# A change to a kernel

A Trainium2 kernel in raw Bass. Each change is traced through the code before it is run; then its result is given, and at the end why.

## The inputs

From the reference program:

~~~python
kernel_name = 'mk_perceiver_d2_seqx_r2_29f6d4'
~~~

The reference program's inputs, by name, type and shape:

~~~text
x: float32 [8, 64, 512]
ctx_1024: float32 [8, 1601, 512]
L0_xattn_W: float32 [512, 512]
L0_xattn_b: float32 [512]
L0_attn_time_decay: float32 [512]
L0_attn_time_first: float32 [512]
L0_attn_time_mix_k: float32 [512]
L0_attn_time_mix_v: float32 [512]
L0_attn_time_mix_r: float32 [512]
L0_attn_Wk: float32 [512, 512]
L0_attn_Wv: float32 [512, 512]
L0_attn_Wr: float32 [512, 512]
L0_attn_Wo: float32 [512, 512]
L0_ffn_controller: float32 [512, 16, 4]
L0_ffn_f1: float32 [512, 16, 4, 64]
L0_ffn_f2: float32 [16, 4, 64, 512]
L0_ffn_bias: float32 [16, 4, 64]
L1_xattn_Wq: float32 [512, 512]
L1_xattn_Wk: float32 [512, 512]
L1_xattn_Wv: float32 [512, 512]
L1_xattn_Wp: float32 [512, 512]
L1_xattn_bp: float32 [512]
L1_attn_Wq: float32 [512, 512]
L1_attn_Wk: float32 [512, 512]
L1_attn_Wv: float32 [512, 512]
L1_attn_Wo: float32 [512, 512]
L1_ffn_weight_q: int8 [512, 512]
L1_ffn_weight_scale: float32 [512]
L1_ffn_bias: float32 [512]
~~~

## The kernel

This version passes the check below. Parts that the changes do not touch are left out, as marked.

~~~python
from contextlib import ExitStack
import concourse.bass as bass
from concourse import mybir
ALU = mybir.AluOpType
ACT = mybir.ActivationFunctionType
AX = mybir.AxisListType
F32 = mybir.dt.float32
BF16 = mybir.dt.bfloat16
P = 128
B, T, D = 8, 64, 512
NC = D // P
NT = B * T // P
# ... lines 13 to 19 left out
NE, ES, ESZ = 16, 4, 64
E = NE * ES
EP = E // 2
G = B * T // NE
LN_EPS = 1e-5
# ... lines 25 to 34 left out
PIECE_TILE = (0, 4, 8, 10, KT_N)
# ... lines 36 to 44 left out
def projections():
    jobs = []
# ... lines 47 to 52 left out
def attention(jobs):
    jobs = list(jobs)
# ... lines 55 to 71 left out
def numbered(steps, first=0):
    jobs = [x for x in steps if x[0] not in "soh"]
# ... lines 74 to 78 left out
def at4(steps, b):
    if steps is FIRST4:
        return AT_FIRST4, 0
    return (AT_LAST4 if steps is LAST4 else AT_BATCH4), b * N_BATCH4 + N_FIRST4
def mid_jobs():
    jobs = []
# ... lines 85 to 100 stand in the diff
        add(f"sel{tt}", 4, "da")
# ... lines 102 to 112 stand in the diff
    add("y5", 4, "d")
    add("xqt", 4, "da")
    add("y6", 4, "d")
    return jobs
JOBS = mid_jobs()
JOB = {(name, i): n for n, (name, i, _) in enumerate(JOBS)}
MID = 4
def build(nc, x, ctx_, W0, vecs, Wk, Wv, Wr, Wo, ctrl, f1, f2, Wq4, Wk4, Wv4,
# ... lines 121 to 123 left out
    def natural(w):
        return w.rearrange("(ec p) d -> p ec d", p=P)
    with ExitStack() as es:
# ... lines 127 to 131 left out
        def sem(name):
            if name not in sems:
                sems[name] = es.enter_context(nc.semaphore(name))
            return sems[name]
# ... lines 136 to 138 left out
        R3 = sb("R3", [P, 4, NC, D])
        LT = sb("LT", [P, NC, B * T])
        Z = sb("Z", [P, 2, NC * D])
        X = sb("X", [P, NT, D])
        LN = sb("LN", [P, NT, D])
# ... lines 144 to 147 left out
        mv2 = sb("mv2", [P, NT, 2])
        var = sb("var", [P, NT])
        sd = sb("sd", [P, NT])
        rstd = sb("rstd", [P, NT])
# ... lines 152 to 158 left out
        ewk = sb("ewk", [P, 3 * NC])
# ... lines 160 to 167 left out
        def view(a, n, *dims):
            v = R[:, a:a + n]
            if len(dims) == 2:
                return v.rearrange("p (a b) -> p a b", b=dims[1])
            if len(dims) == 3:
                return v.rearrange("p (a b c) -> p a b c", b=dims[1], c=dims[2])
            return v
# ... lines 175 to 184 left out
        def inc(ins, name, by=1):
            return ins.then_inc(sem(name), by)
        def bank(name, i):
            return BK[JOB[name, i] % MID]
        def filled(name, i):
            j = JOB[name, i]
            return sem(f"mid_full{j % MID}"), j // MID + 1
        def readout(name, i):
            j = JOB[name, i]
            return sem(f"mid_read{j % MID}"), j // MID + 1
# ... lines 195 to 199 left out
        def transposes(pe, name, i, blocks):
            bk = open_bank(pe, name, i)
            for k, (src, rows, cols) in enumerate(blocks):
                last = pe.transpose(bk[0:cols, k * P:k * P + rows], src, ident[0:rows, 0:rows])
            last.then_inc(filled(name, i)[0], 1)
        def product(pe, name, i, lhs, rhs, n=512, rows=P):
            bk = open_bank(pe, name, i)
            for k in range(NC):
                last = pe.matmul(bk[0:rows, 0:n], lhs(k), rhs(k), start=k == 0, stop=k == NC - 1)
            last.then_inc(filled(name, i)[0], 1)
        def evacuate(eng, me, name, dst):
            for j, (n, i, who) in enumerate(JOBS):
                if n == name and who == me:
                    eng.wait_ge(*filled(name, i))
                    o, src = dst(i)
                    ins = eng.tensor_copy(o, src) if me == "d" else eng.copy(o, src)
                    ins.then_inc(readout(name, i)[0], 1)
        def all_read(pe, name, n):
            for i in range(n):
                pe.wait_ge(*readout(name, i))
        def b4(bk):
            return bk[:, :].rearrange("p (a b) -> p a b", b=P)
        mixed = [view(8192 + k * 2048, 2048, NC, D) for k in range(3)]
        ek = view(8192 + 3 * 2048, 2048, NC, D)
# ... lines 224 to 229 stand in the diff
        f2s = view(16384, 16384, EP, D)
        logit = Z[0:E, 0, 0:512]
        permt = Z[0:E, 0, 512:1024]
        permn = Z[:, 0, 1024:1024 + NT * E].rearrange("p (a e) -> p a e", e=E)
        permx = Z[:, 0, 1280:1280 + 512].rearrange("p (a k) -> p a k", k=32)
        permb = Z[:, 1, :].rearrange("p (a e g) -> p a e g", a=NT, g=8)
        inner = Z[:, 1, :].rearrange("p (a k) -> p a k", k=2 * G)
        sel = R3.rearrange("p a c n -> p (a c n)").rearrange("p (c e g) -> p c e g", c=NC, g=G)
        intert = view(0, 8192, NC, G, E)
        intern = view(8192, 8192, G // 2, D)
        MP = M + 1
        KW = NC * MP
        batch4 = KW + CTXW
        keys = [view(u * batch4, KW, NC, MP) for u in range(2)]
        vals = [view(u * batch4 + KW, CTXW, KT_N, D) for u in range(2)]
        free4 = 2 * batch4
        low = [R[:, free4 + k * 2048:free4 + (k + 1) * 2048] for k in range(2)]
        wraw = R3[:, 0], R3[:, 2]
        low_r = [float32r(f"low{k}", free4 + k * 2048) for k in range(2)]
        high_r = [float32r("high0", free4 + 4096), float32r("high1", LT_AT)]
        wlow = [float32r(f"wlow{w}", R3_AT + 2 * w * 2048).rearrange("p (c n) -> p c n", n=D) for w in range(2)]
        whigh = [float32r(f"whigh{w}", R3_AT + (2 * w + 1) * 2048).rearrange("p (c n) -> p c n", n=D) for w in range(2)]
        wq4 = view(batch4 + KW, 2048, NC, D)
        wp4 = view(8704, 2048, NC, D)
        qt = Z[:, 0].rearrange("p (c t) -> p c t", t=B * T)
        ot = qt
        p4 = Z[:, 1, 0:M]
        on = Z[:, 1, M + 1:M + 1 + 256].rearrange("p (a n) -> p a n", n=HD)
        bprow = Z[:, 1, 0:D]
        lnw = LN.rearrange("p a d -> p (a d)")
# ... lines 260 to 277 left out
        xq = view(4096, 2048, NT, D)
        wsrow = R3[:, 3, 0]
        bqrow = R3[:, 3, 1]
        y6 = view(6144, 2048, NT, D)
        block = es.enter_context(nc.Block())
        w0n, w0t = R3[:, 0], Z[:, 0].rearrange("p (a b) -> p a b", b=D)
        ext = R3[:, 1]
        gt = LT
# ... lines 286 to 295 stand in the diff
            for u in range(2):
                for w in range(2):
                    load_context(cn[u][w], 2 * u + w, f"cn{u}{w}_in")
            sp.wait_ge(*filled("g", 3))
            sp.wait_ge(*filled("exb", 0))
            for w, wt in enumerate((Wk, Wv, Wr, Wo)):
                inc(sp.dma_start(bt[w], natural(wt)), f"b{w}_in", 16)
            with sp.Fori(1, B // 4) as i:
                for u in range(2):
                    sp.wait_ge(sem("pv1"), 2 * i - 1 + u)
                    for w in range(2):
                        load_context(cn[u][w], 4 * i + 2 * u + w, f"cn{u}{w}_in")
            def store():
                inc(sp.dma_start(out, X[:, :, :]), "stored", 16)
                sp.wait_ge(sem("stored"), 16)
            if upto == 1:
                sp.wait_ge(sem("o1_read"), NT + 1)
                return store()
            sp.wait_ge(sem("pv1"), NT)
            inc(sp.dma_start(f2s, f2.rearrange("e s f d -> (e s f) d").rearrange("(q p) d -> p q d", p=P)), "f2_in", 16)
            inc(sp.dma_start(CW[:, :, :], ctrl.rearrange("d e s -> d (e s)").rearrange("(c p) n -> p c n", p=P)), "cw_in", 16)
# ... lines 317 to 323 stand in the diff
                for q in range(4):
                    sp.wait_ge(sem(f"f1_in{q}"), 16)
                sp.wait_ge(sem("cw_in"), 32)
                sp.wait_ge(sem("f2_in"), 16)
                sp.wait_ge(*readout("y2", 3))
                return store()
            if upto == 3:
                sp.wait_ge(*readout("y3", 3))
                return store()
            sp.wait_ge(*filled("inner", 3))
            inc(sp.dma_start(wraw[0], natural(Wk4)), "wk4_in", 16)
            inc(sp.dma_start(wraw[1], natural(Wv4)), "wv4_in", 16)
            sp.wait_ge(*filled("inter", 15))
# ... lines 337 to 346 left out
            def load_batch(b):
                for c in range(KC):
                    if c >= 2:
                        projected(b, c - 2)
                    elif not (isinstance(b, int) and b == 0):
                        projected(b - 1, c + 2)
                    load_chunk(b, c)
            load_batch(0)
            load_batch(1)
            with sp.Fori(2, B) as b:
                load_batch(b)
            sp.wait_ge(sem("pv4"), B - 1)
            inc(sp.dma_start(wp4, natural(Wp4)), "wp4_in", 16)
            for w, wt in enumerate((Wq5, Wk5, Wv5, Wo5)):
                inc(sp.dma_start(dt[w], natural(wt)), f"d{w}_in", 16)
            inc(sp.dma_start(wq32, natural(wq)), "wq_in", 16)
            if upto == 4:
                sp.wait_ge(sem("wq_in"), 16)
                for w in range(4):
                    sp.wait_ge(sem(f"d{w}_in"), 16)
                sp.wait_ge(*readout("y4", 3))
                return store()
            sp.wait_ge(*filled("y4", 3))
            inc(sp.dma_start(wsrow, ws.unsqueeze(0).to_broadcast([P, D])), "row_in", 16)
            inc(sp.dma_start(bqrow, bq.unsqueeze(0).to_broadcast([P, D])), "row_in", 16)
            if upto == 5:
                sp.wait_ge(sem("wq_in"), 16)
                sp.wait_ge(sem("row_in"), 32)
                sp.wait_ge(*readout("y5", 3))
# ... lines 376 to 381 left out
        def _(pool):
# ... lines 383 to 386 left out
            for i in range(4):
                pool.wait_ge(*readout("g", i))
            inc(pool.tensor_copy(GP[:, :, :], gt[:, :, 0:P]), "gp")
            with pool.Fori(1, NT) as p:
                pool.wait_ge(sem("s1"), 4 * p + 2)
# ... lines 392 to 397 stand in the diff
                                   base=0, pattern=[[-16, 8]], channel_multiplier=1), "gmask")
            pool.wait_ge(sem("gmask"), 2)
            inc(pool.affine_select(out=gmask[:, :], in_=gmask[:, :], compare_op=ALU.is_ge, fill=0.0,
# ... lines 401 to 403 left out
            def spread_queries(dst, src):
                for j in range(4):
                    rows = slice(32 * j, 32 * j + 32)
# ... lines 407 to 415 left out
            for i in range(4):
                pool.wait_ge(*readout("q4", i))
            pool.wait_ge(*filled("ln3", 3))
# ... lines 419 to 427 left out
            pool.wait_ge(sem("qb"), B)
            for i in range(4):
                pool.wait_ge(*readout("q5", i))
# ... lines 431 to 433 left out
            with pool.Fori(0, 2) as g:
                pool.wait_ge(sem("s5"), 4 * g + 4)
                for w in range(4):
# ... lines 437 to 465 stand in the diff
                    if JOBS[JOB[f"sel{tt}", c]][2] == me:
                        eng.wait_ge(*filled(f"sel{tt}", c))
                        copy(sel[:, c, :, tt * 8:(tt + 1) * 8],
                             bank(f"sel{tt}", c)[:, :].rearrange("p (e g) -> p e g", g=8)
                             ).then_inc(readout(f"sel{tt}", c)[0], 1)
        def inter_dst(n):
            q, c = n // 4, n % 4
            return (intert[:, c, :, 16 * q:16 * q + 16],
                    bank("inter", n)[:, :].rearrange("p (e g) -> p g e", g=G))
        def steps4(eng, run):
            run(FIRST4, None, None)
            run(BATCH4, 0, 0)
            with eng.Fori(0, B // 2 - 1) as i:
                for u in (1, 0):
                    run(BATCH4, 2 * i + 2 - u, u)
            run(LAST4, B - 1, 1)
# ... lines 482 to 488 stand in the diff
                product(pe, "ex", ec, lambda k: w0t[:, k, ec * P:(ec + 1) * P], lambda k: LT[:, k, :])
            for i in range(4):
                pe.wait_ge(*readout("ex", i))
            pe.wait_ge(sem("w0_in"), 16)
            for dc in range(NC):
                product(pe, "g", dc, lambda k: w0n[:, k, dc * P:(dc + 1) * P], lambda k: ext[:, k, :])
            pe.wait_ge(sem("v_in"), 16)
            bk = open_bank(pe, "exb", 0)
# ... lines 497 to 500 left out
            last.then_inc(filled("exb", 0)[0], 1)
            for i in range(4):
                pe.wait_ge(*readout("g", i))
            pe.wait_ge(*readout("exb", 0))
            inc(pe.nop(), "s1", 2)
            with pe.Fori(0, B // 4) as i:
                for u in range(2):
                    p = 2 * i + u
                    def ctx_transposes(c):
                        for t in chunk_tiles(c):
                            n = tile_keys(t)
                            for w in range(2):
                                if c == 0 and t == 0:
                                    pe.wait_ge(sem(f"cn{u}{w}_in"), 32 * i + 32)
# ... lines 515 to 555 left out
                    inc(last, "pv1")
            if upto == 1:
                return
# ... lines 559 to 577 stand in the diff
            for k in range(NC):
                last = pe.matmul(bk[0:E, :], CW[:, k, :], LT[:, k, :], start=k == 0, stop=k == NC - 1)
            last.then_inc(filled("logit", 0)[0], 1)
            pe.wait_ge(sem("permt"), 1)
            transposes(pe, "permt", 0, [(permt[:, tt * P:(tt + 1) * P], E, P) for tt in range(NT)])
            for tt in range(NT):
                pe.wait_ge(sem("permb"), tt + 1)
                for c in range(NC):
                    bk = open_bank(pe, f"sel{tt}", c)
                    pe.matmul(bk[:, :], LN[:, tt, c * P:(c + 1) * P], permb[:, tt, :, :], start=True,
                              stop=True).then_inc(filled(f"sel{tt}", c)[0], 1)
            for tt in range(NT):
                all_read(pe, f"sel{tt}", NC)
            for q in range(4):
                pe.wait_ge(sem(f"f1_in{q}"), 16)
# ... lines 593 to 601 stand in the diff
                pe.wait_ge(*readout("inner", q))
# ... lines 603 to 617 stand in the diff
                for i in range(4):
# ... lines 619 to 627 stand in the diff
                product(pe, "q4", ec, lambda k: wq4[:, k, ec * P:(ec + 1) * P], lambda k: LT[:, k, :])
            for i in range(4):
                pe.wait_ge(*readout("q4", i))
# ... lines 631 to 641 left out
            def run4(steps, b, u):
# ... lines 643 to 650 left out
                for kind, x in steps:
                    job = kind, x
                    if kind == "k":
                        c, ec = x
# ... lines 655 to 657 left out
                        bk = bank4(job)
                        last = three_products(bk[:, 0:n], 0, slice(ec * P, (ec + 1) * P), c, slice(0, n), True)
                        done4(job, last)
                    elif kind == "v":
                        n, c = min(P, MP - x * P), piece_of(x)
                        bk, first = bank4(job), (x - PIECE_TILE[c]) * P
# ... lines 664 to 674 left out
                    elif kind == "pt":
                        pr, g = x
                        pe.wait_ge(sem("e4"), 32 * b + 4 * pr + g + 5)
                        bk = bank4(job)
# ... lines 679 to 683 left out
                    elif kind == "o":
                        if x == 0:
                            pe.wait_ge(sem("on4"), 2 * b + 2)
                        for t in range(KT_N):
# ... lines 688 to 691 left out
                            for r in range(2):
                                rows = slice(r * T, (r + 1) * T)
# ... lines 694 to 697 left out
                    elif kind == "ot":
# ... lines 699 to 701 left out
                                                on[:, 4 * x:4 * x + 4, :].rearrange("p a c -> p (a c)"), ident[:, :]))
            steps4(pe, run4)
            pe.wait_ge(sem("wp4_in"), 16)
# ... lines 705 to 715 stand in the diff
            for w, name in enumerate(("q5", "k5")):
                for ec in range(NC):
                    product(pe, name, ec, lambda k: dt[w][:, k, ec * P:(ec + 1) * P], lambda k: LT[:, k, :])
            for b in range(B):
                product(pe, "v5", b, lambda k: LT[:, k, b * T:(b + 1) * T], lambda k: dt[2][:, k, :], rows=T)
# ... lines 721 to 750 left out
            for i in range(2):
                pe.wait_ge(sem(f"pt5_read{i}"), B // 2 + 1)
            pe.wait_ge(sem("ot5_read"), B + 1)
# ... lines 754 to 761 left out
            for tt in range(NT):
                pe.wait_ge(*readout("xqt", tt))
# ... lines 764 to 772 stand in the diff
                dve.tensor_scalar(ext[:, i, :], bank("ex", i)[:, :], col["b0"][:, i:i + 1], None,
                                  ALU.add).then_inc(readout("ex", i)[0], 1)
            evacuate(dve, "d", "g", lambda i: (gt[:, i, :], bank("g", i)[:, :]))
            evacuate(dve, "d", "exb", lambda i: (exb[:, :], bank("exb", 0)[:, 0:NT]))
# ... lines 777 to 779 left out
            with dve.Fori(0, B // 4) as i:
                for u in range(2):
# ... lines 782 to 801 left out
                    for g in (0, 2):
                        dve.wait_ge(sem("pt1_full0"), 2 * p + g // 2 + 1)
                        last = dve.tensor_copy(pt1[:, 4 * g:4 * g + 4, :], b4(BK[2]))
                        inc(last, "pt1_read0")
                    dve.wait_ge(sem("e1"), p + 2)
                    inc(dve.reciprocal(rinv[:, 0:1], rs[:, 0:1]), "ri1")
                    dve.wait_ge(sem("ri1"), p + 1)
                    dve.wait_ge(sem("pv1"), p + 1)
                    xp = X[:, bass.ds(p, 1), :].rearrange("p a d -> p (a d)")
                    inc(dve.scalar_tensor_tensor(out=xp, in0=SC[:, 1536:2048], scalar=rinv[:, 0:1], in1=xp,
# ... lines 812 to 829 stand in the diff
                for c in range(NC):
# ... lines 831 to 870 stand in the diff
                              ALU.add).then_inc(readout("logit", 0)[0], 1)
            dve.wait_ge(*readout("logit", 0))
            lg = logit.rearrange("p (g t) -> p g t", t=NE)
            inc(dve.tensor_reduce(gmx[:, :], lg, AX.X, ALU.max), "gmx")
            dve.wait_ge(sem("gmx"), 1)
            inc(dve.tensor_tensor(permt.rearrange("p (g t) -> p g t", t=NE), lg,
                                  gmx[:, :].unsqueeze(2).to_broadcast([E, G, NE]), ALU.is_equal), "permt")
# ... lines 878 to 883 left out
            dve.wait_ge(*readout("permt", 0))
# ... lines 885 to 889 left out
            dve.wait_ge(*filled("sel3", 3))
            inc(dve.memset(inner, 0.0), "inner0")
            dve.wait_ge(sem("inner0"), 1)
            for q in range(4):
                dve.wait_ge(*filled("inner", q))
                pairs = bank("inner", q)[:, :].rearrange("p (j g) -> p j g", g=64)
                for r in range(2):
                    rows = slice(64 * r, 64 * r + 64)
                    dst = inner[rows, 8 * q:8 * q + 8, 32 * r:32 * r + 32]
                    inc(dve.tensor_tensor(dst, pairs[rows, :, 32 * r:32 * r + 32],
                                          fbias[rows, 8 * q:8 * q + 8].unsqueeze(2).to_broadcast([64, 8, G]),
                                          ALU.add), "inner_b")
                dve.wait_ge(sem("inner_b"), 2 * q + 2)
                dst = inner[:, 8 * q:8 * q + 8, :]
# ... lines 904 to 918 stand in the diff
            evacuate(dve, "d", "q4", lambda i: (qt[:, i, :], bank("q4", i)[:, :]))
            for n in range(RING4):
                inc(dve.nop(), f"read4_{n}", 1 + (n < SKIP4))
            inc(dve.nop(), "on4", 2)
            def run4(steps, b, u):
                at, before = at4(steps, b)
                nxt, nu = (0, 0) if steps is FIRST4 else (b + 1, 1 - u)
                def copied(x, dst, src):
# ... lines 927 to 934 left out
                for kind, x in steps:
                    if kind == "k":
                        c, ec = x
# ... lines 938 to 951 left out
                    elif kind == "o" and x == HP - 1:
# ... lines 953 to 958 left out
                        for r in range(2):
                            rows = slice(64 * r, 64 * r + 64)
                            inc(dve.tensor_tensor(on[rows, :, :], BK[3][rows, :].rearrange("p (a n) -> p a n", n=64)
                                                  [:, :, 32 * r:32 * r + 32],
                                                  rinv[rows, :].unsqueeze(2).to_broadcast([64, HP, HD]), ALU.mult), "on4")
                    elif kind == "ot":
                        copied((kind, x), ot[:, 2 * x:2 * x + 2, bass.ds(b * T, T)],
# ... lines 966 to 977 stand in the diff
            dve.wait_ge(sem("causal"), 3)
            with dve.Fori(0, 2) as g:
# ... lines 980 to 997 left out
                for w in range(4):
                    dve.wait_ge(sem("ri5"), 4 * g + w + 1)
                    dve.wait_ge(sem("pv5"), 4 * g + w + 1)
                    for r in range(2):
                        rows = slice(64 * r, 64 * r + 64)
                        inc(dve.tensor_tensor(on5[rows, w, :].rearrange("p (a n) -> p a n", n=HD),
                                              SC[rows, w * 512:(w + 1) * 512].rearrange("p (a n) -> p a n", n=64)
# ... lines 1005 to 1018 stand in the diff
                inc(dve.tensor_reduce(mx[:, tt:tt + 1], LN[:, tt, :], AX.X, ALU.max, apply_absolute_value=True), "amax")
            dve.wait_ge(sem("amax"), 4)
            inc(dve.tensor_scalar(mx[:, 4:8], mx[:, 0:4], Q_EPS, 1.0 / 127.0, ALU.max, ALU.mult), "xs")
            dve.wait_ge(sem("xs"), 1)
            inc(dve.reciprocal(nb[:, 0:4], mx[:, 4:8]), "xs")
# ... lines 1024 to 1034 left out
            evacuate(dve, "d", "xqt", lambda tt: (xqt[:, :, tt * P:(tt + 1) * P], b4(bank("xqt", tt))))
            for tt in range(NT):
                dve.wait_ge(*filled("y6", tt))
                dve.scalar_tensor_tensor(out=y6[:, tt, :], in0=bank("y6", tt)[:, :], scalar=mx[:, 4 + tt:5 + tt],
                                         in1=wsrow, op0=ALU.mult, op1=ALU.mult).then_inc(readout("y6", tt)[0], 1)
                dve.wait_ge(*readout("y6", tt))
                dve.wait_ge(sem("xbq"), tt + 1)
# ... lines 1042 to 1049 stand in the diff
                act.activation(ext[:, i, :], bank("ex", i)[:, :], ACT.Identity,
                               bias=col["b0"][:, i:i + 1]).then_inc(readout("ex", i)[0], 1)
            evacuate(act, "a", "g", lambda i: (gt[:, i, :], bank("g", i)[:, :]))
# ... lines 1053 to 1055 left out
            with act.Fori(0, B // 4) as i:
                for u in range(2):
# ... lines 1058 to 1069 left out
                    act.wait_ge(sem("pt1_full1"), 2 * p + 1)
                    inc(act.copy(pt1[:, 4:8, :], b4(BK[3])), "pt1_read1")
                    act.wait_ge(sem("pt1_full1"), 2 * p + 2)
# ... lines 1073 to 1084 stand in the diff
            for w in range(3):
                for c in range(NC):
# ... lines 1087 to 1120 stand in the diff
                at, before = at4(steps, b)
                nxt = 0 if steps is FIRST4 else b + 1
                def split_high(c):
                    n = NC * piece_n(c, 1)
                    act.wait_ge(sem(f"chunk_in{c % 2}"), 16 * (KC // 2 * nxt + c // 2 + 1))
                    inc(act.copy(high_r[c % 2][:, 0:n], low[c % 2][:, 0:n]), "high")
# ... lines 1127 to 1132 left out
                for kind, x in steps:
# ... lines 1134 to 1137 left out
                    elif kind == "pt":
# ... lines 1139 to 1142 left out
                        last = act.copy(pt4[g][:, 0:full, :], b4(BK[n])[:, 0:full, :])
                        if g == KC - 1:
                            last = act.copy(pt4[g][0:MR, full, :], BK[n][0:MR, full * P:(full + 1) * P])
                        inc(last, f"read4_{n}")
# ... lines 1147 to 1156 stand in the diff
            inc(act.nop(), "pt5_read0")
            inc(act.nop(), "pt5_read1")
            inc(act.nop(), "ot5_read")
            with act.Fori(0, 2) as g:
# ... lines 1161 to 1163 left out
                for w in range(4):
                    act.wait_ge(sem(f"pt5_full{w % 2}"), 2 * g + w // 2 + 1)
                    pairs = pt5[0:T, w, :, :].rearrange("p (a r) n -> p a r n", r=2)
                    for r in range(2):
                        last = act.copy(pairs[:, :, r, :], b4(BK[1 + w % 2])[r * T:(r + 1) * T, :, :])
                    inc(last, f"pt5_read{w % 2}")
                for w in range(4):
                    act.wait_ge(sem("ot5_full"), 4 * g + w + 1)
                    inc(act.copy(ot[:, :, bass.ds((4 * g + w) * T, T)],
# ... lines 1173 to 1179 stand in the diff
            "L0_attn_time_mix_r", "L0_ffn_bias"]
def laid_out(inputs):
    import numpy as np
    ctx = inputs["ctx_1024"]
    padded = np.concatenate([ctx, np.zeros((B, M % 2, D), ctx.dtype)], axis=1)
    pieces = [padded[:, PIECE_TILE[c] * P:][:, :piece_n(c, 1)] for c in range(KC)]
    ctx_t = np.concatenate([c.reshape(B, -1, NC, P).transpose(0, 3, 2, 1).reshape(B, P, -1) for c in pieces], axis=2)
# ... lines 1187 to 1204 left out
def kernel(**inputs):
# ... lines 1206 to 1210 left out
    for name, a in laid_out({name: np.asarray(a) for name, a in inputs.items()}).items():
        arrays[f"in_{name}"] = a
        args.append(nc.dram_tensor(f"in_{name}", a.shape, mybir.dt.from_np(a.dtype), kind="ExternalInput").ap())
    args.append(nc.dram_tensor("out_0", (B, T, D), F32, kind="ExternalOutput").ap())
# ... lines 1215 to 1217 left out
~~~

## The check

Each version is built for the chip and then run in the instruction-level simulator with its race detector on. The run must end, and the outputs must be finite and agree with the reference within bounds. A version can fail by a data race, a semaphore race, a deadlock, NaN or inf, wrong values, a read of memory that it has not written, or a refusal by the build. The simulator fills memory that was never written with NaN and refuses most reads of bytes that still belong to an earlier tile.

## Change 1, to the kernel above

~~~diff
--- before.py
+++ after.py
@@ -85,16 +85,21 @@
     def add(name, n, engines):
         for i in range(n):
             jobs.append((name, i, engines[i % len(engines)]))
-    add("ln0", 4, "da")
+    def add_normed(name, s):
+        for tt in range(NT):
+            jobs.append((name, tt, "d"))
+            if tt:
+                jobs.append((f"ln{s}", tt - 1, "a"))
+        jobs.append((f"ln{s}", NT - 1, "a"))
+    add("ln0", 4, "a")
     add("ex", 4, "da")
     add("g", 4, "da")
     add("exb", 1, "d")
-    add("ln1", 4, "da")
-    add("k", 4, "a")
-    add("v", 4, "d")
+    add("ln1", 4, "a")
+    for c in range(NC):
+        jobs += [("k", c, "a"), ("v", c, "d")]
     add("r", 4, "a")
-    add("y2", 4, "d")
-    add("ln2", 4, "da")
+    add_normed("y2", 2)
     add("logit", 1, "d")
     add("permt", 1, "a")
     for tt in range(4):
@@ -102,11 +107,9 @@
     add("inner", 4, "d")
     add("inter", 16, "da")
     add("intert", 16, "da")
-    add("y3", 4, "d")
-    add("ln3", 4, "da")
+    add_normed("y3", 3)
     add("q4", 4, "da")
-    add("y4", 4, "d")
-    add("ln4", 4, "da")
+    add_normed("y4", 4)
     add("q5", 4, "da")
     add("k5", 4, "da")
     add("v5", 8, "a")
@@ -224,6 +227,8 @@
         ekv, sr, num, den = R3[:, 0], R3[:, 1], LN, LT
         sa, sbb = (Z[:, k].rearrange("p (c t) -> p c t", t=B * T) for k in (0, 1))
         rwkv = mixed[0]
+        decay = view(4096, 2048, NC, B * T)
+        kept = view(6144, 512)
         def steps(v):
             return v.rearrange("p c (b t) -> p (c b) t", t=T)
         f1s = [view(q * 4096, 4096, NC, 1024) for q in range(4)]
@@ -286,10 +291,11 @@
         bt = [R3[:, w] for w in range(4)]
         @block.sync
         def _(sp):
-            inc(sp.dma_start(X[:, :, :], x), "x_in", 16)
-            inc(sp.dma_start(w0n, natural(W0)), "w0_in", 16)
+            for tt in range(NT):
+                inc(sp.dma_start(X[:, tt, :], x[:, tt, :]), f"x{tt}_in", 16)
             inc(sp.dma_start(w0t, natural(W0t)), "w0t_in", 16)
             inc(sp.dma_start(vcols[:, :], vecs), "v_in", 16)
+            inc(sp.dma_start(w0n, natural(W0)), "w0_in", 16)
             def load_context(dst, b, name):
                 inc(sp.dma_start(dst[:, 0:MF, :], ctx_[b, 0:MF * P, :].rearrange("(p t) d -> p t d", t=MF)), name, 16)
                 inc(sp.dma_start(dst[0:MR, MF, :], ctx_[b, MF * P:M, :]), name, 16)
@@ -317,7 +323,7 @@
             inc(sp.dma_start(tiecol[:, :], tie), "cw_in", 16)
             f1v = f1.rearrange("d e s f -> d (e s f)").rearrange("(c p) n -> p c n", p=P)
             for q in range(4):
-                if q == 2:
+                if q == 1:
                     sp.wait_ge(*filled("y2", 3))
                 inc(sp.dma_start(f1s[q], f1v[:, :, q * 1024:(q + 1) * 1024]), f"f1_in{q}", 16)
             if upto == 2:
@@ -392,6 +398,10 @@
                 inc(pool.tensor_copy(GP[:, :, :], gt[:, :, bass.ds(p * P, P)]), "gp")
             if upto == 1:
                 return
+            pool.wait_ge(sem("pv1"), NT)
+            inc(pool.memset(kept, 1.0), "kept")
+            pool.wait_ge(sem("kept"), 1)
+            inc(pool.memset(kept.rearrange("p (b t) -> p b t", t=T)[:, :, 0:1], 0.0), "kept")
             inc(pool.memset(gmask[:, :], 1.0), "gmask")
             pool.wait_ge(sem("gmask"), 1)
             inc(pool.affine_select(out=gmask[:, :], in_=gmask[:, :], compare_op=ALU.is_ge, fill=0.0,
@@ -437,29 +447,48 @@
                     last = spread_queries(lambda rows, j: q5v[rows, w, :, j // 2, (j % 2) * T:(j % 2 + 1) * T],
                                           lambda rows: qt[rows, :, bass.ds((4 * g + w) * T, T)])
                 inc(last, "qb5")
-        def ln_stats(dve, s):
-            for tt in range(NT):
+        def norm(dve, s, first=None, slow=False):
+            def statistics(tt):
+                if first:
+                    first(tt)
                 inc(dve.bn_stats(stats[:, tt, :], X[:, tt, :]), "ln_stats")
-            dve.wait_ge(sem("ln_stats"), 4 * s + 4)
-            for tt in range(NT):
+                dve.wait_ge(sem("ln_stats"), NT * s + tt + 1)
                 inc(dve.bn_aggr(mv2[:, tt, :], stats[:, tt, :]), "ln_mv")
-            dve.wait_ge(sem("ln_mv"), 4 * s + 4)
-            inc(dve.tensor_scalar(var[:, :], mv2[:, :, 1], LN_EPS, None, ALU.add), "ln_var")
-            dve.wait_ge(sem("ln_sd"), s + 1)
-            inc(dve.reciprocal(rstd[:, :], sd[:, :]), "ln_rstd")
-            dve.wait_ge(sem("ln_rstd"), s + 1)
-            for tt in range(NT):
+                dve.wait_ge(sem("ln_mv"), NT * s + tt + 1)
+                inc(dve.tensor_scalar(var[:, tt:tt + 1], mv2[:, tt, 1:2], LN_EPS, None, ALU.add), "ln_var")
+            def rows(tt):
+                dve.wait_ge(sem("ln_sd"), NT * s + tt + 1)
+                inc(dve.reciprocal(rstd[:, tt:tt + 1], sd[:, tt:tt + 1]), "ln_rstd")
+                dve.wait_ge(sem("ln_rstd"), NT * s + tt + 1)
                 inc(dve.tensor_scalar(LN[:, tt, :], X[:, tt, :], mv2[:, tt, 0:1], rstd[:, tt:tt + 1],
                                       ALU.subtract, ALU.mult), "ln_rows")
-        def ln_sqrt(act, s):
-            act.wait_ge(sem("ln_var"), s + 1)
-            inc(act.activation(sd[:, :], var[:, :], ACT.Sqrt), "ln_sd")
-        def ln_transposes(pe, s):
-            for tt in range(NT):
-                pe.wait_ge(sem("ln_rows"), 4 * s + tt + 1)
-                transposes(pe, f"ln{s}", tt, [(LN[:, tt, c * P:(c + 1) * P], P, P) for c in range(NC)])
-        def ln_out(eng, me, s):
-            evacuate(eng, me, f"ln{s}", lambda tt: (LT[:, :, tt * P:(tt + 1) * P], b4(bank(f"ln{s}", tt))))
+            late = 0 if slow else 1
+            for tt in range(NT + late):
+                if tt < NT:
+                    statistics(tt)
+                if tt >= late:
+                    rows(tt - late)
+        def norm_sqrt(act, s, tt):
+            act.wait_ge(sem("ln_var"), NT * s + tt + 1)
+            inc(act.activation(sd[:, tt:tt + 1], var[:, tt:tt + 1], ACT.Sqrt), "ln_sd")
+        def norm_act(act, s):
+            for tt in range(NT + 1):
+                if tt < NT:
+                    norm_sqrt(act, s, tt)
+                if tt:
+                    norm_out(act, s, tt - 1)
+        def norm_out(act, s, tt):
+            act.wait_ge(*filled(f"ln{s}", tt))
+            act.copy(LT[:, :, tt * P:(tt + 1) * P], b4(bank(f"ln{s}", tt))).then_inc(readout(f"ln{s}", tt)[0], 1)
+        def norm_transposes(pe, s, tt):
+            pe.wait_ge(sem("ln_rows"), NT * s + tt + 1)
+            transposes(pe, f"ln{s}", tt, [(LN[:, tt, c * P:(c + 1) * P], P, P) for c in range(NC)])
+        def normed(pe, s, y):
+            for tt in range(NT + 1):
+                if tt < NT:
+                    y(tt)
+                if tt:
+                    norm_transposes(pe, s, tt - 1)
         def sel_out(eng, me, copy):
             for tt in range(NT):
                 for c in range(NC):
@@ -482,7 +511,8 @@
         @block.tensor
         def _(pe):
             pe.wait_ge(sem("ident"), 1)
-            ln_transposes(pe, 0)
+            for tt in range(NT):
+                norm_transposes(pe, 0, tt)
             all_read(pe, "ln0", 4)
             pe.wait_ge(sem("w0t_in"), 16)
             for ec in range(NC):
@@ -559,19 +589,24 @@
             for k in (0, 1):
                 pe.wait_ge(sem(f"t1_read{k}"), NT * KT_N + 1)
                 pe.wait_ge(sem(f"pt1_read{k}"), 2 * NT + 1)
-            ln_transposes(pe, 1)
-            for w, name in enumerate("kvr"):
-                pe.wait_ge(sem(f"b{w}_in"), 16)
-                pe.wait_ge(sem(f"mixed{w}"), NC)
-                for ec in range(NC):
+            for tt in range(NT):
+                norm_transposes(pe, 1, tt)
+            for ec in range(NC):
+                for w, name in enumerate("kv"):
+                    if ec == 0:
+                        pe.wait_ge(sem(f"b{w}_in"), 16)
+                        pe.wait_ge(sem(f"mixed{w}"), NC)
                     product(pe, name, ec, lambda k: bt[w][:, k, ec * P:(ec + 1) * P], lambda k: mixed[w][:, k, :])
+            pe.wait_ge(sem("b2_in"), 16)
+            pe.wait_ge(sem("mixed2"), NC)
+            for ec in range(NC):
+                product(pe, "r", ec, lambda k: bt[2][:, k, ec * P:(ec + 1) * P], lambda k: mixed[2][:, k, :])
             pe.wait_ge(sem("b3_in"), 16)
             pe.wait_ge(sem("rwkv"), NC)
-            for tt in range(NT):
-                product(pe, "y2", tt, lambda k: rwkv[:, k, tt * P:(tt + 1) * P], lambda k: bt[3][:, k, :])
+            normed(pe, 2, lambda tt: product(pe, "y2", tt, lambda k: rwkv[:, k, tt * P:(tt + 1) * P],
+                                             lambda k: bt[3][:, k, :]))
             if upto == 2:
                 return
-            ln_transposes(pe, 2)
             all_read(pe, "ln2", 4)
             pe.wait_ge(sem("cw_in"), 32)
             bk = open_bank(pe, "logit", 0)
@@ -593,9 +628,11 @@
                 bk = open_bank(pe, "inner", q)
                 for j in range(8):
                     for k in range(NC):
-                        last = pe.matmul(bk[:, j * 64:(j + 1) * 64], f1s[q][:, k, j * P:(j + 1) * P],
-                                         sel[:, k, 2 * (8 * q + j):2 * (8 * q + j) + 2, :],
-                                         start=k == 0, stop=k == NC - 1)
+                        for r in range(2):
+                            last = pe.matmul(bk[64 * r:64 * r + 64, j * 64:(j + 1) * 64],
+                                             f1s[q][:, k, j * P + 64 * r:j * P + 64 * r + 64],
+                                             sel[:, k, 2 * (8 * q + j):2 * (8 * q + j) + 2, :],
+                                             start=k == 0, stop=k == NC - 1)
                 last.then_inc(filled("inner", q)[0], 1)
             pe.wait_ge(sem("f2_in"), 16)
             for q in range(4):
@@ -603,15 +640,17 @@
                 for c in range(NC):
                     bk = open_bank(pe, "inter", 4 * q + c)
                     for j in range(8):
-                        last = pe.matmul(bk[:, j * 64:(j + 1) * 64], f2s[:, 8 * q + j, c * P:(c + 1) * P],
-                                         inner[:, 8 * q + j, :], start=True, stop=True)
+                        for r in range(2):
+                            last = pe.matmul(bk[64 * r:64 * r + 64, j * 64:(j + 1) * 64],
+                                             f2s[:, 8 * q + j, c * P + 64 * r:c * P + 64 * r + 64],
+                                             inner[:, 8 * q + j, :], start=True, stop=True)
                     last.then_inc(filled("inter", 4 * q + c)[0], 1)
             all_read(pe, "inter", 16)
             for gp in range(G // 2):
                 transposes(pe, "intert", gp, [(intert[:, c, 2 * gp:2 * gp + 2, :].rearrange("p g e -> p (g e)"), P, P)
                                               for c in range(NC)])
             pe.wait_ge(sem("permx"), 2)
-            for tt in range(NT):
+            def combination(tt):
                 for i in range(4):
                     pe.wait_ge(*readout("intert", 4 * tt + i))
                 bk = open_bank(pe, "y3", tt)
@@ -619,9 +658,9 @@
                     last = pe.matmul(bk[i * 32:(i + 1) * 32, :], permx[:, 4 * tt + i, :], intern[:, 4 * tt + i, :],
                                      start=True, stop=True)
                 last.then_inc(filled("y3", tt)[0], 1)
+            normed(pe, 3, combination)
             if upto == 3:
                 return
-            ln_transposes(pe, 3)
             all_read(pe, "ln3", 4)
             pe.wait_ge(sem("wq4_in"), 16)
             for ec in range(NC):
@@ -705,11 +744,10 @@
             jobs_done = (N_FIRST4 + (B - 1) * N_BATCH4) * RING4 + len(AT_LAST4)
             for n in range(RING4):
                 pe.wait_ge(sem(f"read4_{n}"), (jobs_done - n + RING4 - 1) // RING4 + 1)
-            for tt in range(NT):
-                product(pe, "y4", tt, lambda k: ot[:, k, tt * P:(tt + 1) * P], lambda k: wp4[:, k, :])
+            normed(pe, 4, lambda tt: product(pe, "y4", tt, lambda k: ot[:, k, tt * P:(tt + 1) * P],
+                                             lambda k: wp4[:, k, :]))
             if upto == 4:
                 return
-            ln_transposes(pe, 4)
             all_read(pe, "ln4", 4)
             for w in range(4):
                 pe.wait_ge(sem(f"d{w}_in"), 16)
@@ -764,9 +802,7 @@
                 product(pe, "y6", tt, lambda k: xqt[:, k, tt * P:(tt + 1) * P], lambda k: wqt[:, k, :])
         @block.vector
         def _(dve):
-            dve.wait_ge(sem("x_in"), 16)
-            ln_stats(dve, 0)
-            ln_out(dve, "d", 0)
+            norm(dve, 0, lambda tt: dve.wait_ge(sem(f"x{tt}_in"), 16))
             dve.wait_ge(sem("v_in"), 16)
             for i in (0, 2):
                 dve.wait_ge(*filled("ex", i))
@@ -812,18 +848,19 @@
                                                  op0=ALU.mult, op1=ALU.add), "o1_read")
             if upto == 1:
                 return
-            def add_rows(name):
-                for tt in range(NT):
+            def add_row(name):
+                def add(tt):
                     dve.wait_ge(*filled(name, tt))
                     dve.tensor_tensor(X[:, tt, :], X[:, tt, :], bank(name, tt)[:, :],
                                       ALU.add).then_inc(readout(name, tt)[0], 1)
+                    dve.wait_ge(*readout(name, tt))
+                return add
             inc(dve.tensor_scalar(mix1[:, :], vcols[:, 12:24], -1.0, 1.0, ALU.mult, ALU.add), "mix1")
             dve.wait_ge(sem("o1_read"), NT + 1)
-            ln_stats(dve, 1)
+            norm(dve, 1)
             for w in range(3):
                 inc(dve.memset(steps(mixed[w])[:, :, 0:1], 0.0), "first0")
-            ln_out(dve, "d", 1)
-            for tt in (1, 3):
+            for tt in range(NT):
                 dve.wait_ge(*readout("ln1", tt))
             dve.wait_ge(sem("first0"), 3)
             for w, name in enumerate(("mk", "mv", "mr")):
@@ -831,40 +868,31 @@
                     dve.wait_ge(sem(f"before{w}"), c + 1)
                     inc(dve.scalar_tensor_tensor(out=mixed[w][:, c, :], in0=LT[:, c, :], scalar=col[name][:, c:c + 1],
                                                  in1=mixed[w][:, c, :], op0=ALU.mult, op1=ALU.add), f"mixed{w}")
+            dve.wait_ge(sem("decay"), NC)
             for c in range(NC):
                 dve.wait_ge(*readout("k", c))
+                inc(dve.tensor_tensor_scan(sbb[:, c, :], decay[:, c, :], ek[:, c, :], 0.0, ALU.mult, ALU.add), "scan")
                 dve.wait_ge(*filled("v", c))
                 dve.tensor_tensor(ekv[:, c, :], ek[:, c, :], bank("v", c)[:, :], ALU.mult).then_inc(readout("v", c)[0], 1)
-            for c in range(NC):
                 dve.wait_ge(*readout("v", c))
-            dve.wait_ge(sem("ew"), 2)
-            with dve.Fori(0, B) as b:
-                for c in range(NC):
-                    for src, dst in ((ekv, sa), (ek, sbb)):
-                        last = dve.tensor_tensor_scan(dst[:, c, bass.ds(b * T, T)],
-                                                      ewk[:, c:c + 1].to_broadcast([P, T]),
-                                                      src[:, c, bass.ds(b * T, T)], 0.0, ALU.mult, ALU.add)
-                inc(last, "scan")
-            dve.wait_ge(sem("scan"), B)
-            for c in range(NC):
-                for dst, src in ((num, sa), (den, sbb)):
-                    dve.wait_ge(sem("own"), 2 * NC)
+                inc(dve.tensor_tensor_scan(sa[:, c, :], decay[:, c, :], ekv[:, c, :], 0.0, ALU.mult, ALU.add), "scan")
+                for dst, src in ((den, sbb), (num, sa)):
+                    dve.wait_ge(sem("own"), 2 * c + 1 + (dst is num))
+                    dve.wait_ge(sem("scan"), 2 * c + 1 + (dst is num))
                     v = dst[:, c, :].rearrange("p (b t) -> p b t", t=T)[:, :, 1:T]
                     s_ = src[:, c, :].rearrange("p (b t) -> p b t", t=T)[:, :, 0:T - 1]
                     inc(dve.tensor_tensor(v, v, s_, ALU.add), "nd")
                 dve.wait_ge(sem("nd"), 2 * c + 2)
                 inc(dve.reciprocal(den[:, c, :], den[:, c, :]), "rden")
+                dve.wait_ge(sem("rden"), c + 1)
+                inc(dve.tensor_tensor(num[:, c, :], num[:, c, :], den[:, c, :], ALU.mult), "wkv")
+            for c in range(NC):
+                dve.wait_ge(sem("wkv"), c + 1)
                 dve.wait_ge(*readout("r", c))
-                inc(dve.tensor_tensor(num[:, c, :], num[:, c, :], sr[:, c, :], ALU.mult), "nsr")
-                dve.wait_ge(sem("rden"), c + 1)
-                dve.wait_ge(sem("nsr"), c + 1)
-                inc(dve.tensor_tensor(rwkv[:, c, :], num[:, c, :], den[:, c, :], ALU.mult), "rwkv")
-            add_rows("y2")
+                inc(dve.tensor_tensor(rwkv[:, c, :], num[:, c, :], sr[:, c, :], ALU.mult), "rwkv")
+            norm(dve, 2, add_row("y2"), slow=True)
             if upto == 2:
                 return
-            dve.wait_ge(*readout("y2", 3))
-            ln_stats(dve, 2)
-            ln_out(dve, "d", 2)
             dve.wait_ge(sem("cw_in"), 32)
             dve.wait_ge(*filled("logit", 0))
             dve.tensor_scalar(logit, bank("logit", 0)[0:E, :], tiecol[:, 0:1], None,
@@ -904,15 +932,12 @@
                 dve.tensor_scalar(dst, dst, 0.0, None, ALU.max).then_inc(readout("inner", q)[0], 1)
             evacuate(dve, "d", "inter", inter_dst)
             evacuate(dve, "d", "intert", lambda gp: (intern[:, gp, :], bank("intert", gp)[:, :]))
-            add_rows("y3")
+            norm(dve, 3, add_row("y3"))
             if upto == 3:
                 return
             for w in range(2):
                 dve.wait_ge(sem("whigh"), w + 1)
                 inc(dve.tensor_tensor(wlow[w], wraw[w], whigh[w].bitcast(F32), ALU.subtract), "split")
-            dve.wait_ge(*readout("y3", 3))
-            ln_stats(dve, 3)
-            ln_out(dve, "d", 3)
             dve.wait_ge(sem("bp_in"), 16)
             for tt in range(NT):
                 inc(dve.tensor_tensor(X[:, tt, :], X[:, tt, :], bprow, ALU.add), "xbp")
@@ -966,12 +991,9 @@
                                lambda bk: bk[:, 0:P].rearrange("p (r q) -> p r q", q=T))
             steps4(dve, run4)
             dve.wait_ge(sem("xbp"), 4)
-            add_rows("y4")
+            norm(dve, 4, add_row("y4"), slow=True)
             if upto == 4:
                 return
-            dve.wait_ge(*readout("y4", 3))
-            ln_stats(dve, 4)
-            ln_out(dve, "d", 4)
             evacuate(dve, "d", "q5", lambda i: (qt[:, i, :], bank("q5", i)[:, :]))
             evacuate(dve, "d", "k5", lambda i: (k5[:, i, :], bank("k5", i)[:, :]))
             inc(dve.nop(), "on5", 8)
@@ -1005,14 +1027,12 @@
                                               [:, :, 32 * r:32 * r + 32],
                                               rs[rows, w * 8:w * 8 + 8].unsqueeze(2).to_broadcast([64, HP, HD]),
                                               ALU.mult), "on5")
-            add_rows("y5")
+            norm(dve, 5, add_row("y5"), slow=True)
             if upto == 5:
                 return
             dve.wait_ge(sem("wq_in"), 16)
             dve.wait_ge(*filled("y5", 3))
             inc(dve.tensor_copy(wqt, wq8), "wqt")
-            dve.wait_ge(*readout("y5", 3))
-            ln_stats(dve, 5)
             dve.wait_ge(sem("ln_rows"), 24)
             dve.wait_ge(sem("row_in"), 32)
             for tt in range(NT):
@@ -1042,8 +1062,7 @@
                 inc(dve.tensor_tensor(X[:, tt, :], X[:, tt, :], y6[:, tt, :], ALU.add), "out")
         @block.scalar
         def _(act):
-            ln_sqrt(act, 0)
-            ln_out(act, "a", 0)
+            norm_act(act, 0)
             act.wait_ge(sem("v_in"), 16)
             for i in (1, 3):
                 act.wait_ge(*filled("ex", i))
@@ -1073,12 +1092,11 @@
                     inc(act.copy(pt1[0:MR, 12, :], BK[3][0:MR, 0:P]), "pt1_read1")
             if upto == 1:
                 return
-            ln_sqrt(act, 1)
             inc(act.activation(ewk[:, 8:12], col["td"], ACT.Exp), "etd")
             act.wait_ge(sem("etd"), 1)
             inc(act.activation(ewk[:, 0:4], ewk[:, 8:12], ACT.Exp, scale=-1.0), "ew")
             inc(act.activation(ewk[:, 4:8], col["tf"], ACT.Exp), "ew")
-            ln_out(act, "a", 1)
+            norm_act(act, 1)
             act.wait_ge(sem("mix1"), 1)
             act.wait_ge(sem("ew"), 2)
             all_read(act, "ln1", 4)
@@ -1087,34 +1105,34 @@
                     inc(act.activation(mixed[w][:, c, :].rearrange("p (b t) -> p b t", t=T)[:, :, 1:T],
                                        LT[:, c, :].rearrange("p (b t) -> p b t", t=T)[:, :, 0:T - 1],
                                        ACT.Copy, scale=mix1[:, 4 * w + c:4 * w + c + 1]), f"before{w}")
+            act.wait_ge(sem("kept"), 2)
+            for c in range(NC):
+                inc(act.activation(decay[:, c, :], kept, ACT.Copy, scale=ewk[:, c:c + 1]), "decay")
             for c in range(NC):
                 act.wait_ge(*filled("k", c))
                 act.activation(ek[:, c, :], bank("k", c)[:, :], ACT.Exp).then_inc(readout("k", c)[0], 1)
-            act.wait_ge(sem("mixed2"), NC)
-            for c in range(NC):
                 act.wait_ge(*readout("k", c))
+                if c == 0:
+                    act.wait_ge(sem("mixed2"), NC)
                 inc(act.activation(den[:, c, :], ek[:, c, :], ACT.Copy, scale=ewk[:, 4 + c:5 + c]), "own")
-            for c in range(NC):
                 act.wait_ge(*readout("v", c))
                 inc(act.activation(num[:, c, :], ekv[:, c, :], ACT.Copy, scale=ewk[:, 4 + c:5 + c]), "own")
             for c in range(NC):
                 act.wait_ge(*filled("r", c))
                 act.activation(sr[:, c, :], bank("r", c)[:, :], ACT.Sigmoid).then_inc(readout("r", c)[0], 1)
+            norm_act(act, 2)
             if upto == 2:
                 return
-            ln_sqrt(act, 2)
-            ln_out(act, "a", 2)
             evacuate(act, "a", "permt", lambda i: (permn, b4(bank("permt", 0))[:, :, 0:E]))
             sel_out(act, "a", act.copy)
             evacuate(act, "a", "inter", inter_dst)
             evacuate(act, "a", "intert", lambda gp: (intern[:, gp, :], bank("intert", gp)[:, :]))
+            norm_act(act, 3)
             if upto == 3:
                 return
             for w, name in enumerate(("wk4_in", "wv4_in")):
                 act.wait_ge(sem(name), 16)
                 inc(act.copy(whigh[w], wraw[w]), "whigh")
-            ln_sqrt(act, 3)
-            ln_out(act, "a", 3)
             evacuate(act, "a", "q4", lambda i: (qt[:, i, :], bank("q4", i)[:, :]))
             inc(act.nop(), "e4", 4)
             def run4(steps, b, u):
@@ -1147,10 +1165,9 @@
                         if g == KC - 1 and pr + 1 < HP:
                             exponentials(pr + 1)
             steps4(act, run4)
+            norm_act(act, 4)
             if upto == 4:
                 return
-            ln_sqrt(act, 4)
-            ln_out(act, "a", 4)
             evacuate(act, "a", "q5", lambda i: (qt[:, i, :], bank("q5", i)[:, :]))
             evacuate(act, "a", "k5", lambda i: (k5[:, i, :], bank("k5", i)[:, :]))
             evacuate(act, "a", "v5", lambda b: (v5[0:T, b, :], bank("v5", b)[0:T, :]))
@@ -1173,7 +1190,8 @@
                                  BK[3][:, 0:256].rearrange("p (k q) -> p k q", q=T)), "ot5_read")
             if upto == 5:
                 return
-            ln_sqrt(act, 5)
+            for tt in range(NT):
+                norm_sqrt(act, 5, tt)
             evacuate(act, "a", "xqt", lambda tt: (xqt[:, :, tt * P:(tt + 1) * P], b4(bank("xqt", tt))))
 _OUTS = [((B, T, D), "float32")]
 _VECTORS = ["L0_xattn_b", "L0_attn_time_decay", "L0_attn_time_first", "L0_attn_time_mix_k", "L0_attn_time_mix_v",
~~~

### Trace

1. The diff, hunk by hunk.
 - Job list: `ln*` banks go to ACT alone. `k` and `v` interleave as k0, v0, k1, v1 and so on. `y2`/`y3`/`y4` interleave with `ln2`/`ln3`/`ln4`.
 - Views: `decay` = R[4096:6144], `kept` = R[6144:6656].
 - SP: X arrives as four DMAs on `x{tt}_in`; `w0_in` moves later; f1 piece q=1 waits for `y2` 3.
 - Pool: memsets `kept`, semaphore `kept` to 2.
 - Norm helpers: per-tile counts on `ln_stats`, `ln_mv`, `ln_var`, `ln_sd`, `ln_rstd`, `ln_rows`.
 - PE: interleaved k/v products, `normed` loops, column-halved `inner` and `inter` matmuls.
 - DVE: per-chunk scans, `wkv`, then `rwkv`; `norm(...)` with `add_row`.
 - ACT: `decay`, per-chunk `own`, `norm_act` calls.

2. Does the job list match PE issue order? `add_normed("y2", 2)` gives y0, y1, ln0, y2, ln1, y3, ln2, ln3. `normed` issues y(0); y(1), transposes 0; y(2), transposes 1; y(3), transposes 2; transposes 3. The orders agree. k/v also agrees: for each `ec`, name k then v. Indices: ln0 0-3, ex 4-7, g 8-11, exb 12, ln1 13-16, k0 17, v0 18, k1 19, v1 20, k2 21, v2 22, k3 23, v3 24, r 25-28.

3. Can the interleaved norm deadlock? With `late` = 1, DVE does stat0, stat1, rows0, stat2, rows1, stat3, rows2, rows3. stat1 needs y(1), which PE issues before the transposes of tile 0. stat2 needs y(2), after transposes 0, which need rows0, already done. ACT does sqrt0, sqrt1, out0, sqrt2, and so on; out0 needs transposes 0, which need only rows0 and hence sqrt0. With `slow`, DVE does stat0, rows0, stat1; PE has already issued y(0) and y(1). Banks: ln of tile 2 reuses ln of tile 0's bank, read by out0 before sqrt2. No cycle.

4. Per-tile counts: `ln_sd` is raised once per tile by ACT and waited at `NT * s + tt + 1`. For s=5, tt=3 this is 24, matching the kept `dve.wait_ge(sem("ln_rows"), 24)`. In s=5 `norm_sqrt` runs four times. The numbers fit.

5. `kept`/`decay`: Pool waits `pv1` = NT, then writes `kept` with a wait between its two memsets. ACT waits `kept` 2 before reading, and DVE waits `decay` NC before scanning. `f1s[1]` covers R[4096:8192], and its load now waits `filled("y2", 3)`, which follows `rwkv`, which follows all scans. The early `f1s[0]` is R[0:4096]. `decay` is zero at each t=0, so one scan of 512 restarts per batch. This closes.

6. `den` = LT and `num` = LN: ACT writes `den` after `act.wait_ge(sem("mixed2"), NC)`. DVE raises `mixed0`, `mixed1`, `mixed2` in that order, so its reads of LT are finished. `num` follows the readout of v, after the ln1 transposes have finished reading LN. The add into `den` waits `own` 2c+1 and `scan` 2c+1; the add into `num` waits 2c+2 on both. ACT's own-order is den c, num c. The counts hold at c=0 (1, 2) and c=3 (7, 8).

7. Does the new k/v interleaving disturb weights still in use? `bt = [R3[:, w] for w in range(4)]`, so Wk sits in R3[:, 0] and Wv in R3[:, 1]. The unchanged line `ekv, sr, num, den = R3[:, 0], R3[:, 1], LN, LT` puts `ekv` over Wk. In the old order all four k products were issued before any v, so filled v0 implied that Wk was finished with. That protection came from the order alone.

8. New order by hand, c = 0. PE issues k0, v0, k1. DVE does `dve.wait_ge(*filled("v", c))` with v0, then writes `ekv[:, 0, :]`, columns 0 to 511 of R3[:, 0, 0]. PE's k1 reads `bt[0][:, k, 128:256]` for k=0..3; its k=0 operand is R3[:, 0, 0, 128:256], inside the bytes DVE writes. Does a wait make k1 precede that write? The write needs only v0, the job before k1. Does one make k1 follow it? k1 is job 19, bank 3, whose earlier job is ln1 2 (15), read long before. Neither holds, so the two accesses are unordered.

9. Later trips. k2 (job 21, bank 1) can at most wait on k0's readout (job 17, ACT); it also reads R3[:, 0, 0, 256:384] with no wait on ekv 0. v2 (job 22) reuses v0's bank, whose readout is the `ekv` multiply itself, so k3, issued after v2, reads R3[:, 0, 0, 384:512] after it has been replaced by products. `ekv[:, 1, :]` likewise meets k2 and k3 at R3[:, 0, 1]. So k3 takes wrong weights on every schedule, and k1 and k2 conflict with DVE's write. The Trainium skill's architecture page says engines run in parallel and synchronise only through semaphores, so without a wait for k1 or a later PE job PE queue order cannot protect against DVE.

10. `sr` in R3[:, 1] is written after r is filled, after every v product, so Wv is safe. `rwkv` = mixed[0] is written after r's readouts, after the k products. Safe.

11. `inner`: `bk[64 * r:64 * r + 64, ...]` accumulates two halves k by k in one bank. The Trainium skill's PSUM page clears bits per bank and quadrant; partitions 0-63 and 64-127 are separate quadrants, and each j finishes before the next starts. Each output column range therefore accumulates properly. `inter` uses single start/stop products.

12. Other moves: `whigh` on ACT now follows `norm_act(act, 3)`; the DVE split that needs it follows `norm(dve, 3)`, so no cycle appears. `w0_in` is still waited before g.

13. Weighing: the overwrite of Wk by `ekv` during the k products is certain. It shows first as unordered PE reads (k1) against the DVE write, with the race detector on; wrong values from k3 come later. The forecast is a data race in SBUF.

Verdict before the run: it fails with a data race (chance of passing: 4 in 100).

### Result

The version failed with a data race.

~~~text
RaceCondition: Single-core race (core 0)
WRITE(R3) without proper synchronization with prior op READ(R3) which is PE instruction #789, but this WRITE is only synchronized with PE instructions through #788.
Prior Instruction I-1104 :  PE Matmult wait:S[mid_read3]>=4 out=[dt.float32@B7_set:[[512, 128], [1, 512]]] in=[dt.float32@R_set+8192:[[32768, 128], [1, 512]], dt.float32@R3_set+128:[[8192, 128], [1, 128]]] start_tensor_calc=True stop_tensor_calc=False tile_size=(128, 128) tile_position=(0, 0) 
Current Instruction I-6770 : DVE TensorTensor wait:S[mid_full2]>=5 out=[dt.float32@R3_set:[[8192, 128], [1, 512]]] in=[dt.float32@R_set+14336:[[32768, 128], [1, 512]], dt.float32@B6_set:[[512, 128], [1, 512]]] op=AluOpType.mult  update:S[mid_read2]++1
~~~

## Trying a fix

Steps 7 to 9 found it: DVE I-6770 writes `ekv` 0 over Wk's `R3_set+128` operand of k1 (PE #789), ordered only through #788. Waiting for k3 first would deadlock, since v2 needs v0's bank. `ekv` needs other storage: `ek`, once its scan and `den` copy finish.

~~~diff
--- before.py
+++ after.py
@@ -225,5 +225,5 @@
         mixed = [view(8192 + k * 2048, 2048, NC, D) for k in range(3)]
         ek = view(8192 + 3 * 2048, 2048, NC, D)
-        ekv, sr, num, den = R3[:, 0], R3[:, 1], LN, LT
+        ekv, sr, num, den = ek, R3[:, 1], LN, LT
         sa, sbb = (Z[:, k].rearrange("p (c t) -> p c t", t=B * T) for k in (0, 1))
         rwkv = mixed[0]
@@ -873,4 +873,6 @@
                 dve.wait_ge(*readout("k", c))
                 inc(dve.tensor_tensor_scan(sbb[:, c, :], decay[:, c, :], ek[:, c, :], 0.0, ALU.mult, ALU.add), "scan")
+                dve.wait_ge(sem("scan"), 2 * c + 1)
+                dve.wait_ge(sem("own"), 2 * c + 1)
                 dve.wait_ge(*filled("v", c))
                 dve.tensor_tensor(ekv[:, c, :], ek[:, c, :], bank("v", c)[:, :], ALU.mult).then_inc(readout("v", c)[0], 1)
~~~

Wk is no longer overwritten during the k products. The in-place multiply waits for both other readers of `ek` chunk c: the first scan at `scan` 2c+1 and ACT's `den` copy at `own` 2c+1. That copy needs no v of its own chunk, so no cycle arises. `f1s[3]` still arrives after `y2` 3. The remaining risk is a later fault that this early stop hid. Chance of passing: 80 in 100.

The patched version passed the check.

The run confirms that the overlap on Wk was the whole fault under this check; no chip ran the patched version. The patch cures it: `ekv` no longer lies over Wk, and `ek` chunk c is overwritten only after its scan and its `den` copy. It gives up the overlap of that copy with the `ekv` multiply. Another place, untried, is Wk's own column block c, read by the kc product alone; the chunk would then be strided.

## Why change 1 failed

Engines run in parallel and only semaphores order them: the rule comes from the Trainium skill's architecture page. Before the change every k product was issued ahead of any v, so `filled("v", 0)` also showed that PE had finished with Wk.

A chip would be harmed: v2 reuses v0's bank, released by the `ekv` multiply, so k3, issued after v2, reads replaced weights.

The trace in hindsight. The forecast was right, by the true cause. Steps 7 and 8 decided it. Step 3's "need only rows0" is false: PE issues y(1) before transposes 0, and their bank must be free (ln2 tile 0 is job 31, bank 3, after r2, job 27). Step 8's "needs only v0" is false: DVE has also waited for `decay` and for `readout("k", 0)`; neither follows k1, so the finding stands. The patched version passed with the norm loops, the counts, `decay`, `kept` and the split matmuls as the change wrote them, so the check found no second fault there. `open_bank`, on which steps 8 and 9, the deadlock named before the patch and the claim about a chip lean, is left out; the message shows its wait for k1. Step 9's wrong k3 weights were not run, since the race stopped the run first.

To carry over. When products that were issued in separate groups are interleaved, check each result buffer that aliases one of their operands: the wait on a later group's bank may have been all that showed the earlier group's reads were over.
